# A change to a kernel

A Trainium2 kernel in raw Bass. Each change is traced through the code before it is run; then its result is given, and at the end why.

## The inputs

From the reference program:

~~~python
kernel_name = 'mk_xattn_ffn_d1_seqx_r4_7eadc7'
~~~

The reference program's inputs, by name, type and shape:

~~~text
x: float32 [2, 512, 1024]
ctx_4096: float32 [2, 1024, 1024]
L0_xattn_x1_scale: float32 [1]
L0_xattn_x1_zp: float32 [1]
L0_xattn_x2_scale: float32 [1]
L0_xattn_x2_zp: float32 [1]
L0_ffn_rmsnorm_weight: float32 [1024]
L0_ffn_Wg: float32 [2752, 1024]
L0_ffn_Wu: float32 [2752, 1024]
L0_ffn_Wd: float32 [1024, 2752]
~~~

## The kernel

This version passes the check below.

~~~python
from contextlib import ExitStack
import concourse.bass as bass
from concourse import mybir
ALU = mybir.AluOpType
ACT = mybir.ActivationFunctionType
F32 = mybir.dt.float32
F16 = mybir.dt.float16
BF16 = mybir.dt.bfloat16
AX_X = mybir.AxisListType.X
P = 128
BANK = 512
MAGIC = float(3 * 2 ** 22)
TAG = float(0x6600)
TAG_VALUE = 1536.0
Q_MAX8 = 255.0
CENTRE = 128.0
Q_MAX7 = 127.0
SCALE_MIN = 1e-8
LN_EPS = 1e-5
RMS_EPS = 1e-6
def xattn_ffn_kernel(nc, x, ctx_in, x1_scale, x1_zp, x2_scale, x2_zp, rms_w, w_gate, w_up, w_down, out):
    BATCH, S, D = x.shape
    SK = ctx_in.shape[1]
    I = w_gate.shape[0]
    T = BATCH * S
    TT = T // P
    TB = S // P
    KD = D // P
    KS = SK // P
    IT = -(-I // P)
    I_LAST = I - (IT - 1) * P
    HALF = T // 2
    HT = TT // 2
    STEP = 4
    LOOPS = 4
    IL = STEP * LOOPS
    ITAIL = IT - IL
    assert BATCH == 2 and T == 2 * BANK and D == 2 * BANK and KS == KD == 2 * LOOPS and ITAIL == 6
    x_rows = x.rearrange("b s d -> (b s) d")
    out_rows = out.rearrange("b s d -> (b s) d")
    x1_dram = nc.dram_tensor("x1_scratch", [T, D], F32, kind="Internal").ap()
    with ExitStack() as ctx:
        def sb(name, shape, dt):
            return ctx.enter_context(nc.sbuf_tensor(name, shape, dt))
        def sem(name):
            return ctx.enter_context(nc.semaphore(name))
        hidden = sb("hidden", [P, IT, T], F32)
        wdT = sb("wdT", [P, IT, D], BF16)
        qT = sb("qT", [P, KD, T], BF16)
        w_stage = sb("w_stage", [P, 2, 2, D], F32)
        wT = sb("wT", [P, ITAIL, 2, KD, P], BF16)
        s_rows = sb("s_rows", [P, T], F32)
        gate_buf = sb("gate_buf", [P, T], F32)
        part_max = sb("part_max", [P, T], F32)
        ident16 = sb("ident16", [P, P], F16)
        ident32 = sb("ident32", [P, P], F32)
        ones32 = sb("ones32", [P, P], F32)
        ones16 = sb("ones16", [P, P], BF16)
        spread = sb("spread", [P, 2, P], F32)
        prm = sb("prm", [P, 4], F32)
        cst = sb("cst", [P, 10], F32)
        ln_stat = sb("ln_stat", [P, 4 * TT, 6], F32)
        mv1 = sb("mv1", [P, TT, 2], F32)
        mv2 = sb("mv2", [P, TT, 2], F32)
        ln_a = sb("ln_a", [P, TT], F32)
        ln_b = sb("ln_b", [P, TT], F32)
        ln_t = sb("ln_t", [P, 4, TT], F32)
        row_term = sb("row_term", [P, TT], F32)
        norm2 = sb("norm2", [P, 5, TT], F32)
        s_act = sb("s_act", [P, TT], F32)
        q_scale = sb("q_scale", [P, TT], F32)
        w_amax = sb("w_amax", [P, STEP, 2], F32)
        w_scale = sb("w_scale", [P, ITAIL, 2], F32)
        w_inv = sb("w_inv", [P, STEP, 2], F32)
        d_amax = sb("d_amax", [P, 2], F32)
        d_scale = sb("d_scale", [P, KD], F32)
        d_inv = sb("d_inv", [P, 2], F32)
        m2 = sb("m2", [P, 3, TT], F32)
        s2 = sb("s2", [P, TT], F32)
        x_t = [hidden[:, t, :] for t in range(TT)]
        ctx_stage = [hidden[:, TT + k, :] for k in range(KS)]
        flat = hidden[:, :, :].rearrange("p i t -> p (i t)")
        d_stage = [flat[:, (IL + 3 * s) * T:(IL + 3 * s) * T + IT * P] for s in range(2)]
        ctx_q = [wdT[:, n, :] for n in range(BATCH * KS)]
        aT = [wdT[:, BATCH * KS + t, :].rearrange("p (k t) -> p k t", k=KD) for t in range(TB)]
        aT += [hidden[:, IL + 3 + t // 2, :].bitcast(BF16)[:, t % 2 * D:(t % 2 + 1) * D].rearrange("p (k t) -> p k t", k=KD)
               for t in range(TB)]
        rms_b = wdT[:, BATCH * KS + 4:BATCH * KS + 6, :].rearrange("p a d -> p (a d)").bitcast(F32)
        def word_slot(s):
            return wT[:, s, :, :, :].rearrange("p a k i -> p (a k i)").bitcast(F32)
        stage = [[w_stage[:, s, n, :] for n in range(2)] for s in range(2)]
        stage += [[word_slot(2 * s + n) for n in range(2)] for s in range(1, 3)]
        stage_pair = [w_stage[:, 0, :, :], w_stage[:, 1, :, :]] + [
            wT[:, 2 * s:2 * s + 2, :, :, :].rearrange("p s a k i -> p (s a k i)").bitcast(F32)
            .rearrange("p (n d) -> p n d", n=2) for s in range(1, 3)]
        ln_buf = [word_slot(2 + s) for s in range(4)]
        x1_buf = [word_slot(4), word_slot(5)]
        col_term = [gate_buf, part_max]
        q2 = [wT[:, 2 * s:2 * s + 2, :, :, :].rearrange("p s a k i -> p (s a k) i")[:, 0:IT, :]
              for s in range(2)]
        y_buf = [word_slot(4), word_slot(5)]
        d_rows = w_stage[:, 0, 0, :]
        h_max = w_stage[:, 0, 1, 0:HALF]
        spread4 = w_stage[:, 0, 1, HALF:2 * HALF].rearrange("p (n i) -> p n i", n=HT)
        x1_back = [w_stage[:, 1, s, :] for s in range(2)]
        def low_halves(words):
            return words.bitcast(F16).rearrange("p (n two) -> p n two", two=2)[:, :, 0]
        acc = ctx.enter_context(nc.psum_tensor("acc", [P, 4, BANK], F32))
        tp = ctx.enter_context(nc.psum_tensor("tp", [P, 4, 2 * BANK], F16))
        acc_pair = [acc[:, 2 * s:2 * s + 2, :].rearrange("p a n -> p (a n)") for s in range(2)]
        tp32 = [tp[:, s, :].bitcast(F32) for s in range(4)]
        prm_in, rms_in = sem("prm_in"), sem("rms_in")
        x_in = [sem(f"x_in{t}") for t in range(TT)]
        ctx_ld = [sem(f"ctx_ld{k}") for k in range(KS)]
        w_in = [sem(f"w_in{s}") for s in range(STEP)]
        d_in = [sem(f"d_in{s}") for s in range(2)]
        x1_in = [sem(f"x1_in{s}") for s in range(2)]
        x1_stored, out_stored = sem("x1_stored"), [sem(f"out_stored{s}") for s in range(2)]
        ident_made, prm_step, cst_made = sem("ident_made"), sem("prm_step"), sem("cst_made")
        row_stat, row_aggr, ln1_step, ln1_root = sem("row_stat"), sem("row_aggr"), sem("ln1_step"), sem("ln1_root")
        a_scaled, a_rounded, a_turned, a_made = sem("a_scaled"), sem("a_rounded"), sem("a_turned"), sem("a_made")
        c_scaled, c_rounded, c_made = sem("c_scaled"), sem("c_rounded"), sem("c_made")
        attn_mm, rows_summed, col_made = sem("attn_mm"), sem("rows_summed"), sem("col_made")
        row_made, xr_made, xc_made, x1_made = sem("row_made"), sem("xr_made"), sem("xc_made"), sem("x1_made")
        q_step, ln2_stat, ln2_root, q_coef = sem("q_step"), sem("ln2_stat"), sem("ln2_root"), sem("q_coef")
        yw_made, yw_maxed = sem("yw_made"), sem("yw_maxed")
        q_rounded, q_turned, q_made = sem("q_rounded"), sem("q_turned"), sem("q_made")
        w_maxed, w_scaled, w_coef = sem("w_maxed"), sem("w_scaled"), sem("w_coef")
        w_rounded = [sem("wg_rounded"), sem("wu_rounded")]
        w_turned = [sem("wg_turned"), sem("wu_turned")]
        w_made = [sem("wg_made"), sem("wu_made")]
        pad_zeroed, d_padded = sem("pad_zeroed"), sem("d_padded")
        d_maxed, d_scaled, d_coef, d_rounded = sem("d_maxed"), sem("d_scaled"), sem("d_coef"), sem("d_rounded")
        d_turned, d_made = sem("d_turned"), sem("d_made")
        gate_mm, up_mm, gate_lin, gate_act, h_made = sem("gate_mm"), sem("up_mm"), sem("gate_lin"), sem("gate_act"), sem("h_made")
        part_maxed, h_maxed, h_turned, m2_step = sem("part_maxed"), sem("h_maxed"), sem("h_turned"), sem("m2_step")
        r_spread, r_made, h_scaled, q2_made = sem("r_spread"), sem("r_made"), sem("h_scaled"), sem("q2_made")
        ds_spread, ds_turned, ds_made = sem("ds_spread"), sem("ds_turned"), sem("ds_made")
        pool_met = sem("pool_met")
        down_mm, y_made, out_made = sem("down_mm"), sem("y_made"), sem("out_made")
        order = [("turn_a", t) for t in range(6)] + [("row_sum", 0), ("turn_a", 6), ("turn_a", 7), ("row_sum", 1)]
        order += [("col_sum", 0), ("attn", 0), ("attn", 1), ("attn", 2), ("col_sum", 1)]
        for t in range(3, TT):
            order += [("attn", t), ("turn_q", t - 3)]
        order += [("turn_q", TT - 3), ("turn_q", TT - 2), ("turn_q", TT - 1)]
        in_acc = [s for s in order if s[0] in ("col_sum", "attn")]
        place = {s: n for n, s in enumerate(in_acc)}
        block = ctx.enter_context(nc.Block())
        @block.sync
        def _(sp):
            for n, s in enumerate((x1_scale, x1_zp, x2_scale, x2_zp)):
                sp.dma_start(prm[:, n:n + 1], s.rearrange("(a n) -> a n", a=1).to_broadcast([P, 1])).then_inc(prm_in, 16)
            for t in range(TT):
                sp.dma_start(x_t[t], x_rows[t * P:(t + 1) * P, :]).then_inc(x_in[t], 16)
            for b in range(BATCH):
                for k in range(KS):
                    if b > 0:
                        sp.wait_ge(c_made, k + 1)
                    sp.dma_start(ctx_stage[k], ctx_in[b, k * P:(k + 1) * P, :]).then_inc(ctx_ld[k], 16)
                if b == 0:
                    sp.dma_start(rms_b, rms_w.rearrange("(a d) -> a d", a=1).to_broadcast([P, D])).then_inc(rms_in, 16)
            def load_w(i, slot, rows=P):
                for n, w in enumerate((w_gate, w_up)):
                    src = w[bass.ds(i * P, rows), :]
                    sp.dma_start(stage[slot][n][0:rows, :], src).then_inc(w_in[slot], 16)
            def load_w_after(turned, i, slot, rows=P):
                for n in range(2):
                    sp.wait_ge(w_turned[n], turned)
                load_w(i, slot, rows)
            def load_d(j, slot):
                sp.dma_start(d_stage[slot][:, 0:I], w_down[bass.ds(j * P, P), :]).then_inc(d_in[slot], 16)
            load_w(0, 0)
            load_w(1, 1)
            load_d(0, 0)
            for t in range(TT):
                sp.wait_ge(x1_made, t + 1)
                sp.dma_start(x1_dram[t * P:(t + 1) * P, :], x_t[t]).then_inc(x1_stored, 16)
            load_d(1, 1)
            sp.wait_ge(q_turned, TT)
            load_w(2, 2)
            load_w(3, 3)
            with sp.Fori(1, LOOPS) as n:
                for c in range(STEP):
                    i = n * STEP + c
                    load_w_after(i - STEP + 1, i, c)
                    if c % 2:
                        j = n * 2 + c // 2
                        sp.wait_ge(d_turned, j * 3 - 3)
                        load_d(j, c // 2)
            for i in range(IL, IT):
                load_w_after(i - STEP + 1 if i < IL + 2 else i - 1, i, i % 2, P if i < IT - 1 else I_LAST)
            def load_x1(t):
                if t >= 2:
                    sp.wait_ge(out_made, t - 1)
                sp.dma_start(x1_back[t % 2], x1_dram[t * P:(t + 1) * P, :]).then_inc(x1_in[t % 2], 16)
            sp.wait_ge(x1_stored, 16 * TT)
            for n in range(2):
                sp.wait_ge(w_turned[n], IT)
            load_x1(0)
            load_x1(1)
            for t in range(TT):
                sp.wait_ge(out_made, t + 1)
                sp.dma_start(out_rows[t * P:(t + 1) * P, :], y_buf[t % 2]).then_inc(out_stored[t % 2], 16)
                if t + 2 < TT:
                    load_x1(t + 2)
            for s in range(2):
                sp.wait_ge(out_stored[s], 16 * TT // 2)
        @block.gpsimd
        def _(pool):
            pool.memset(ident16[:, :], 0.0).then_inc(ident_made, 1)
            pool.memset(ident32[:, :], 0.0).then_inc(ident_made, 1)
            pool.memset(ones32[:, :], 1.0).then_inc(ident_made, 1)
            pool.memset(ones16[:, :], 1.0).then_inc(ident_made, 1)
            pool.wait_ge(ident_made, 4)
            for m in (ident16, ident32):
                pool.affine_select(out=m[:, :], in_=m[:, :], compare_op=ALU.not_equal, fill=1.0, base=0,
                                   pattern=[[-1, P]], channel_multiplier=1).then_inc(ident_made, 1)
            for s in range(2):
                pool.memset(d_stage[s][:, I:IT * P], MAGIC + TAG).then_inc(d_padded, 1)
            def finish_ctx(n):
                pool.wait_ge(c_rounded, n + 1)
                pool.tensor_scalar(ctx_q[n], ctx_stage[n % KS], -(MAGIC + CENTRE), 1.0, ALU.add, ALU.mult)\
                    .then_inc(c_made, 1)
            def add_row_term(t):
                pool.wait_ge(row_made, t // TB + 1)
                pool.wait_ge(a_scaled, t + 1)
                pool.tensor_scalar(x_t[t], x_t[t], row_term[:, t:t + 1], 1.0, ALU.add, ALU.mult).then_inc(xr_made, 1)
            def add_col_term(t):
                pool.wait_ge(col_made, t // TB + 1)
                pool.wait_ge(xr_made, t + 1)
                pool.tensor_tensor(x_t[t], x_t[t], col_term[t // TB][:, :], ALU.add).then_inc(xc_made, 1)
            for k in range(KS):
                finish_ctx(k)
                if k % 2:
                    add_row_term(k // 2)
            for k in range(KS):
                if k % 2 == 0:
                    add_col_term(k // 2)
                finish_ctx(KS + k)
            for t in range(TB, TT):
                add_row_term(t)
            for t in range(TB, TT):
                add_col_term(t)
            def round_up_weights(i, slot):
                pool.wait_ge(w_coef, i + 1)
                pool.sem_inc(pool_met, 1)
                pool.tensor_scalar(stage[slot][1], stage[slot][1], w_inv[:, slot, 1:2], MAGIC + TAG,
                                   ALU.mult, ALU.add).then_inc(w_rounded[1], 1)
            def round_down_weights(j, slot):
                pool.wait_ge(d_coef, j + 1)
                pool.sem_inc(pool_met, 1)
                pool.tensor_scalar(d_stage[slot][:, 0:I], d_stage[slot][:, 0:I], d_inv[:, slot:slot + 1], MAGIC + TAG,
                                   ALU.mult, ALU.add).then_inc(d_rounded, 1)
            def body(n):
                for c in range(STEP):
                    if c % 2 == 0:
                        round_down_weights(n * 2 + c // 2, c // 2)
                    round_up_weights(n * STEP + c + 2, (c + 2) % STEP)
            round_up_weights(0, 0)
            round_up_weights(1, 1)
            body(0)
            with pool.Fori(1, LOOPS) as n:
                body(n)
            for i in range(IL + 2, IT - 1):
                round_up_weights(i, i % 2)
                if i == IT - 3:
                    for n in range(2):
                        pool.wait_ge(w_turned[n], i + 1)
                    pool.memset(w_stage[I_LAST:P, i % 2, :, :], 0.0).then_inc(pad_zeroed, 1)
                    pool.wait_ge(pad_zeroed, 1)
            round_up_weights(IT - 1, (IT - 1) % 2)
            for t in range(TT):
                pool.wait_ge(y_made, t + 1)
                pool.wait_ge(x1_in[t % 2], 16 * (t // 2 + 1))
                pool.tensor_tensor(y_buf[t % 2], y_buf[t % 2], x1_back[t % 2], ALU.add).then_inc(out_made, 1)
        @block.scalar
        def _(act):
            def roots(b):
                act.wait_ge(ln1_step, 8 * b + 1)
                t0, t1 = b * TB, (b + 1) * TB
                nc.scalar.activation(ln_t[:, 1, t0:t1], ln_t[:, 0, t0:t1], ACT.Sqrt).then_inc(ln1_root, 1)
            def scale_a(t):
                act.wait_ge(ln1_step, 8 * (t // TB) + 8)
                if t >= 4:
                    act.wait_ge(a_turned, t - 3)
                nc.scalar.activation(ln_buf[t % 4], x_t[t], ACT.Relu, bias=ln_b[:, t:t + 1],
                                     scale=ln_a[:, t:t + 1]).then_inc(a_scaled, 1)
            def scale_ctx(n):
                act.wait_ge(ctx_ld[n % KS], 16 * (n // KS + 1))
                nc.scalar.activation(ctx_stage[n % KS], ctx_stage[n % KS], ACT.Relu, bias=prm[:, 3:4],
                                     scale=cst[:, 1:2]).then_inc(c_scaled, 1)
            def read_row_sums(b):
                act.wait_ge(rows_summed, b + 1)
                nc.scalar.activation(row_term[:, b * TB:(b + 1) * TB], tp32[3][:, b * TB:(b + 1) * TB], ACT.Copy,
                                     scale=cst[:, 8:9]).then_inc(row_made, 1)
            def read_col_sum(b):
                n = place["col_sum", b]
                act.wait_ge(attn_mm, n + 1)
                nc.scalar.activation(col_term[b][:, :], acc_pair[n % 2], ACT.Identity, bias=cst[:, 7:8],
                                     scale=cst[:, 5:6]).then_inc(col_made, 1)
            def root2(t):
                act.wait_ge(ln2_stat, t + 1)
                nc.scalar.activation(norm2[:, 1, t:t + 1], norm2[:, 0, t:t + 1], ACT.Sqrt).then_inc(ln2_root, 1)
            def round_q(t):
                act.wait_ge(q_coef, t + 1)
                nc.scalar.activation(x1_buf[t % 2], x1_buf[t % 2], ACT.Copy, bias=MAGIC + TAG,
                                     scale=q_scale[:, t:t + 1]).then_inc(q_rounded, 1)
            def finish_q(t):
                act.wait_ge(q_turned, t + 1)
                nc.scalar.activation(s_rows[:, t * P:(t + 1) * P], tp32[3][:, P:2 * P], ACT.Copy)
                nc.scalar.activation(qT[:, :, t * P:(t + 1) * P], tp[:, 2, :].rearrange("p (k t) -> p k t", k=KD),
                                     ACT.Copy, bias=-TAG_VALUE).then_inc(q_made, 1)
            def round_gate_weights(i, slot):
                act.wait_ge(w_coef, i + 1)
                nc.scalar.activation(stage[slot][0], stage[slot][0], ACT.Copy, bias=MAGIC + TAG,
                                     scale=w_inv[:, slot, 0:1]).then_inc(w_rounded[0], 1)
            def finish_w(i, n, slot, used):
                act.wait_ge(w_turned[n], i + 1)
                if used:
                    act.wait_ge((gate_mm, up_mm)[n], i - 1)
                nc.scalar.activation(wT[:, slot, n, :, :], tp[:, n, :].rearrange("p (k i) -> p k i", k=KD), ACT.Copy,
                                     bias=-TAG_VALUE).then_inc(w_made[n], 1)
            def finish_d(j, g):
                act.wait_ge(d_turned, j * 3 + (g + 1))
                k = min(8, IT - 8 * g)
                nc.scalar.activation(wdT[:, 8 * g:8 * g + k, bass.ds(j * P, P)],
                                     tp[:, 2 + g % 2, 0:k * P].rearrange("p (k i) -> p k i", k=k), ACT.Copy,
                                     bias=-TAG_VALUE).then_inc(d_made, 1)
            def silu(n, c0, c1):
                act.wait_ge(gate_lin, n + 1)
                nc.scalar.activation(gate_buf[:, c0:c1], gate_buf[:, c0:c1], ACT.Silu).then_inc(gate_act, 1)
            act.wait_ge(cst_made, 1)
            for b in range(BATCH):
                roots(b)
                for t in range(b * TB, (b + 1) * TB):
                    scale_a(t)
                    if b == 1 and t % 2:
                        scale_ctx((t - TB) // 2)
            for k in range(2, KS):
                scale_ctx(k)
                if k == 2:
                    read_row_sums(0)
                if k == 4:
                    read_row_sums(1)
            read_col_sum(0)
            for k in range(KS):
                if k == 5:
                    root2(0)
                scale_ctx(KS + k)
            for t in range(1, TT):
                root2(t)
                round_q(t - 1)
                if t == 1:
                    read_col_sum(1)
                finish_q(t - 1)
                if t == 5:
                    round_gate_weights(0, 0)
            round_q(TT - 1)
            finish_q(TT - 1)
            round_gate_weights(1, 1)
            finish_w(0, 0, 0, False)
            finish_w(0, 1, 0, False)
            def body(n, first):
                for c in range(STEP):
                    i = n * STEP + c
                    used = not (first and c == 0)
                    finish_w(i + 1, 0, (c + 1) % 2, used)
                    round_gate_weights(i + 2, (c + 2) % STEP)
                    silu(i, 0, T)
                    finish_w(i + 1, 1, (c + 1) % 2, used)
                    if c % 2 == 1:
                        for g in range(3):
                            finish_d(n * 2 + c // 2, g)
            body(0, True)
            with act.Fori(1, LOOPS) as n:
                body(n, False)
            for i in range(IL, IT):
                if i + 1 < IT:
                    finish_w(i + 1, 0, i + 1 - IL, i == IL)
                silu(i, (i % 2) * BANK, (i % 2 + 1) * BANK)
                if i + 1 < IT:
                    finish_w(i + 1, 1, i + 1 - IL, i == IL)
                if i + 2 < IT:
                    round_gate_weights(i + 2, i % 2)
            for n in range(IT, IT + ITAIL):
                silu(n, (n % 2) * BANK, (n % 2 + 1) * BANK)
            for j in range(KD):
                if j >= 2:
                    act.wait_ge(ds_turned, j - 1)
                nc.scalar.activation(spread[:, j % 2, :], ones32[:, :], ACT.Copy, scale=d_scale[:, j:j + 1])\
                    .then_inc(ds_spread, 1)
                if j % 4 == 3:
                    act.wait_ge(ds_turned, j + 1)
                    nc.scalar.activation(d_rows[:, (j - 3) * P:(j + 1) * P], tp32[3][:, :], ACT.Copy).then_inc(ds_made, 1)
        @block.vector
        def _(dve):
            prm_n = [0]
            def prm_link(ins):
                prm_n[0] += 1
                ins.then_inc(prm_step, 1)
                dve.wait_ge(prm_step, prm_n[0])
            dve.wait_ge(prm_in, 64)
            prm_link(nc.vector.reciprocal(cst[:, 0:1], prm[:, 0:1]))
            prm_link(nc.vector.reciprocal(cst[:, 1:2], prm[:, 2:3]))
            prm_link(nc.vector.tensor_tensor(cst[:, 2:3], prm[:, 0:1], prm[:, 2:3], ALU.mult))
            prm_link(nc.vector.tensor_scalar(cst[:, 3:4], prm[:, 1:2], -CENTRE, None, ALU.add))
            prm_link(nc.vector.tensor_scalar(cst[:, 4:5], prm[:, 3:4], -CENTRE, None, ALU.add))
            prm_link(nc.vector.scalar_tensor_tensor(out=cst[:, 5:6], in0=cst[:, 3:4], scalar=-1.0, in1=cst[:, 2:3],
                                                    op0=ALU.mult, op1=ALU.mult))
            prm_link(nc.vector.tensor_scalar(cst[:, 6:7], cst[:, 4:5], -float(SK), None, ALU.mult))
            prm_link(nc.vector.tensor_tensor(cst[:, 7:8], cst[:, 5:6], cst[:, 6:7], ALU.mult))
            nc.vector.scalar_tensor_tensor(out=cst[:, 8:9], in0=cst[:, 4:5], scalar=-1.0, in1=cst[:, 2:3],
                                           op0=ALU.mult, op1=ALU.mult).then_inc(cst_made, 1)
            def row_stats(n, dst, src):
                for h in range(2):
                    nc.vector.bn_stats(ln_stat[:, 2 * n + h, :], src[:, h * BANK:(h + 1) * BANK]).then_inc(row_stat, 1)
                dve.wait_ge(row_stat, 2 * n + 2)
                nc.vector.bn_aggr(dst, ln_stat[:, 2 * n:2 * n + 2, :].rearrange("p h s -> p (h s)")).then_inc(row_aggr, 1)
            def ln1(b):
                t0, t1 = b * TB, (b + 1) * TB
                v, mean = ln_t[:, 0, t0:t1], mv1[:, t0:t1, 0]
                root, r, e = ln_t[:, 1, t0:t1], ln_t[:, 2, t0:t1], ln_t[:, 3, t0:t1]
                done = [8 * b]
                def link(ins):
                    done[0] += 1
                    ins.then_inc(ln1_step, 1)
                    dve.wait_ge(ln1_step, done[0])
                for t in range(t0, t1):
                    dve.wait_ge(x_in[t], 16)
                    row_stats(t, mv1[:, t, :], x_t[t])
                dve.wait_ge(row_aggr, t1)
                link(nc.vector.tensor_scalar(v, mv1[:, t0:t1, 1], LN_EPS, None, ALU.add))
                dve.wait_ge(ln1_root, b + 1)
                link(nc.vector.reciprocal(r, root))
                link(nc.vector.tensor_tensor(e, r, r, ALU.mult))
                link(nc.vector.scalar_tensor_tensor(out=e, in0=e, scalar=-0.5, in1=v, op0=ALU.mult, op1=ALU.mult))
                link(nc.vector.scalar_tensor_tensor(out=e, in0=e, scalar=1.5, in1=r, op0=ALU.add, op1=ALU.mult))
                link(nc.vector.tensor_scalar(ln_a[:, t0:t1], e, cst[:, 0:1], None, ALU.mult))
                link(nc.vector.scalar_tensor_tensor(out=e, in0=ln_a[:, t0:t1], scalar=-1.0, in1=mean,
                                                    op0=ALU.mult, op1=ALU.mult))
                link(nc.vector.tensor_scalar(ln_b[:, t0:t1], e, prm[:, 1:2], None, ALU.add))
            def round_a(t):
                dve.wait_ge(a_scaled, t + 1)
                nc.vector.tensor_scalar(ln_buf[t % 4], ln_buf[t % 4], Q_MAX8, MAGIC + TAG - CENTRE, ALU.min, ALU.add)\
                    .then_inc(a_rounded, 1)
            def finish_a(t):
                dve.wait_ge(a_turned, t + 1)
                nc.vector.tensor_scalar(aT[t], tp[:, t % 2, :].rearrange("p (k t) -> p k t", k=KD), -TAG_VALUE, None,
                                        ALU.add).then_inc(a_made, 1)
            def round_ctx(n):
                dve.wait_ge(c_scaled, n + 1)
                nc.vector.tensor_scalar(ctx_stage[n % KS], ctx_stage[n % KS], Q_MAX8, MAGIC, ALU.min, ALU.add)\
                    .then_inc(c_rounded, 1)
            def ln2(t):
                p = t - 1
                if p >= 0:
                    factor, top, inv = (norm2[:, n, p:p + 1] for n in (3, 2, 4))
                    dve.wait_ge(ln2_root, t)
                    nc.vector.reciprocal(factor, norm2[:, 1, p:p + 1]).then_inc(q_step, 1)
                if t < TT:
                    dve.wait_ge(attn_mm, place["attn", t] + 1)
                    dve.wait_ge(xc_made, t + 1)
                    nc.vector.scalar_tensor_tensor(out=x_t[t], in0=acc_pair[place["attn", t] % 2], scalar=cst[:, 2:3],
                                                   in1=x_t[t], op0=ALU.mult, op1=ALU.add).then_inc(x1_made, 1)
                if p >= 0:
                    dve.wait_ge(q_step, 4 * p + 1)
                    dve.wait_ge(yw_maxed, t)
                    nc.vector.tensor_tensor(inv, top, factor, ALU.mult).then_inc(q_step, 1)
                if t < TT:
                    dve.wait_ge(x1_made, t + 1)
                    nc.vector.bn_stats(ln_stat[:, 2 * (TT + t), :], x_t[t][:, 0:BANK]).then_inc(row_stat, 1)
                if p >= 0:
                    dve.wait_ge(q_step, 4 * p + 2)
                    nc.vector.tensor_scalar(s_act[:, p:p + 1], inv, 1.0 / Q_MAX7, SCALE_MIN, ALU.mult, ALU.max)\
                        .then_inc(q_step, 1)
                if t < TT:
                    nc.vector.bn_stats(ln_stat[:, 2 * (TT + t) + 1, :], x_t[t][:, BANK:D]).then_inc(row_stat, 1)
                if p >= 0:
                    dve.wait_ge(q_step, 4 * p + 3)
                    nc.vector.reciprocal(inv, s_act[:, p:p + 1]).then_inc(q_step, 1)
                    if p >= 2:
                        dve.wait_ge(q_turned, p - 1)
                    nc.vector.tensor_scalar(spread[:, p % 2, :], ones32[:, :], s_act[:, p:p + 1], None, ALU.mult)
                if t < TT:
                    dve.wait_ge(row_stat, 2 * (TT + t) + 2)
                    nc.vector.bn_aggr(mv2[:, t, :], ln_stat[:, 2 * (TT + t):2 * (TT + t) + 2, :]
                                      .rearrange("p h s -> p (h s)")).then_inc(row_aggr, 1)
                if p >= 0:
                    dve.wait_ge(q_step, 4 * p + 4)
                    nc.vector.tensor_tensor(q_scale[:, p:p + 1], inv, factor, ALU.mult).then_inc(q_coef, 1)
                if t < TT:
                    dve.wait_ge(row_aggr, TT + t + 1)
                    nc.vector.tensor_scalar(norm2[:, 0, t:t + 1], mv2[:, t, 1:2], 1.0 + RMS_EPS, RMS_EPS * LN_EPS,
                                            ALU.mult, ALU.add).then_inc(ln2_stat, 1)
                    if t == 0:
                        dve.wait_ge(rms_in, 16)
                    if t >= 2:
                        dve.wait_ge(q_turned, t - 1)
                    nc.vector.scalar_tensor_tensor(out=x1_buf[t % 2], in0=x_t[t], scalar=mv2[:, t, 0:1], in1=rms_b,
                                                   op0=ALU.subtract, op1=ALU.mult).then_inc(yw_made, 1)
                    dve.wait_ge(yw_made, t + 1)
                    nc.vector.tensor_reduce(norm2[:, 2, t:t + 1], x1_buf[t % 2], AX_X, ALU.max,
                                            apply_absolute_value=True).then_inc(yw_maxed, 1)
            def weight_scales(i, slot, keep, in_count):
                dve.wait_ge(w_in[slot], in_count)
                nc.vector.tensor_reduce(w_amax[:, slot, :], stage_pair[slot], AX_X, ALU.max,
                                        apply_absolute_value=True).then_inc(w_maxed, 1)
                dve.wait_ge(w_maxed, i + 1)
                nc.vector.tensor_scalar(w_scale[:, keep, :], w_amax[:, slot, :], 1.0 / Q_MAX7, SCALE_MIN,
                                        ALU.mult, ALU.max).then_inc(w_scaled, 1)
                dve.wait_ge(w_scaled, i + 1)
                nc.vector.reciprocal(w_inv[:, slot, :], w_scale[:, keep, :]).then_inc(w_coef, 1)
            def down_scales(j, slot, in_count):
                dve.wait_ge(d_in[slot], in_count)
                nc.vector.tensor_reduce(d_amax[:, slot:slot + 1], d_stage[slot][:, 0:I], AX_X, ALU.max,
                                        apply_absolute_value=True).then_inc(d_maxed, 1)
                dve.wait_ge(d_maxed, j + 1)
                nc.vector.tensor_scalar(d_scale[:, bass.ds(j, 1)], d_amax[:, slot:slot + 1], 1.0 / Q_MAX7, SCALE_MIN,
                                        ALU.mult, ALU.max).then_inc(d_scaled, 1)
                nc.vector.tensor_scalar(d_amax[:, slot:slot + 1], d_amax[:, slot:slot + 1], 1.0 / Q_MAX7, SCALE_MIN,
                                        ALU.mult, ALU.max).then_inc(d_scaled, 1)
                dve.wait_ge(d_scaled, j * 2 + 2)
                nc.vector.reciprocal(d_inv[:, slot:slot + 1], d_amax[:, slot:slot + 1]).then_inc(d_coef, 1)
            def gate(n, keep, sums, c0, c1, t0, before):
                if before is not None:
                    dve.wait_ge(h_made, before)
                dve.wait_ge(gate_mm, n + 1)
                nc.vector.scalar_tensor_tensor(out=gate_buf[:, c0:c1], in0=sums, scalar=w_scale[:, keep, 0:1],
                                               in1=s_rows[:, t0:t0 + c1 - c0], op0=ALU.mult, op1=ALU.mult)\
                    .then_inc(gate_lin, 1)
            def up(n, keep, sums, c0, c1, dst):
                dve.wait_ge(up_mm, n + 1)
                dve.wait_ge(gate_act, n + 1)
                nc.vector.scalar_tensor_tensor(out=dst, in0=sums, scalar=w_scale[:, keep, 1:2], in1=gate_buf[:, c0:c1],
                                               op0=ALU.mult, op1=ALU.mult).then_inc(h_made, 1)
            ln1(0)
            for t in range(TB):
                round_a(t)
                if t > 0:
                    finish_a(t - 1)
            ln1(1)
            finish_a(TB - 1)
            for t in range(TB, TT):
                round_a(t)
                if t > TB:
                    finish_a(t - 1)
                if t % 2:
                    round_ctx((t - TB) // 2)
            finish_a(TT - 1)
            for k in range(2, KS + 5):
                round_ctx(k)
            ln2(0)
            for k in range(KS + 5, 2 * KS):
                round_ctx(k)
            for t in range(1, TT):
                ln2(t)
                if t == 3:
                    weight_scales(0, 0, 0, 32)
                if t == 4:
                    weight_scales(1, 1, 1, 32)
            ln2(TT)
            dve.wait_ge(x1_stored, 16 * TT)
            def body(n, first):
                for c in range(STEP):
                    i = n * STEP + c
                    weight_scales(i + 2, (c + 2) % STEP, (c + 2) % STEP, n * 32 + 32 * ((c + 2) // STEP + 1))
                    gate(i, c, acc_pair[0], 0, T, 0, None if first and c == 0 else i)
                    if c % 2 == 0:
                        down_scales(n * 2 + c // 2, c // 2, n * 16 + 16)
                    up(i, c, acc_pair[1], 0, T, hidden[:, bass.ds(i, 1), :].rearrange("p a t -> p (a t)"))
            body(0, True)
            with dve.Fori(1, LOOPS) as n:
                body(n, False)
            def piece_max(dst, tiles, t):
                return nc.vector.tensor_reduce(dst, hidden[:, tiles[0]:tiles[1], t * P:(t + 1) * P]
                                               .rearrange("p i t -> p t i"), AX_X, ALU.max, apply_absolute_value=True)
            def tail_gate(n):
                i = IL + (n - IL) % ITAIL
                p = n % 2
                gate(n, i - IL, acc[:, 2 * p, :], p * BANK, (p + 1) * BANK, (n - IL) // ITAIL * HALF,
                     max(IL, n - 1))
            def tail_up(n):
                i = IL + (n - IL) % ITAIL
                p, half = n % 2, (n - IL) // ITAIL
                up(n, i - IL, acc[:, 2 * p + 1, :], p * BANK, (p + 1) * BANK, hidden[:, i, half * HALF:(half + 1) * HALF])
            for i in range(IL, IT):
                tail_gate(i)
                if i + 2 < IT:
                    if i + 2 == IT - 1:
                        dve.wait_ge(pad_zeroed, 1)
                    weight_scales(i + 2, i % 2, i + 2 - IL, 32 * (LOOPS + (i + 2 - IL) // 2 + 1))
                if i >= IL + 2:
                    t = i - IL - 2
                    piece_max(part_max[:, t * P:(t + 1) * P], (0, IL), t).then_inc(part_maxed, 1)
                tail_up(i)
            def max_half0(t):
                piece_max(h_max[:, t * P:(t + 1) * P], (IL, IT), t).then_inc(part_maxed, 1)
            def hidden_coefs(half):
                t0, t1 = half * HT, (half + 1) * HT
                dve.wait_ge(h_turned, half + 1)
                nc.vector.tensor_reduce(m2[:, 0, t0:t1], tp32[2].rearrange("p (n i) -> p n i", n=HT), AX_X, ALU.max)\
                    .then_inc(m2_step, 1)
                dve.wait_ge(m2_step, 4 * half + 1)
                nc.vector.tensor_tensor(m2[:, 1, t0:t1], m2[:, 0, t0:t1], s_act[:, t0:t1], ALU.mult).then_inc(m2_step, 1)
                dve.wait_ge(m2_step, 4 * half + 2)
                nc.vector.tensor_scalar(s2[:, t0:t1], m2[:, 1, t0:t1], 1.0 / Q_MAX7, SCALE_MIN, ALU.mult, ALU.max)\
                    .then_inc(m2_step, 1)
                dve.wait_ge(m2_step, 4 * half + 3)
                nc.vector.reciprocal(m2[:, 2, t0:t1], s2[:, t0:t1]).then_inc(m2_step, 1)
                dve.wait_ge(m2_step, 4 * half + 4)
                nc.vector.tensor_tensor(m2[:, 0, t0:t1], m2[:, 2, t0:t1], s_act[:, t0:t1], ALU.mult).then_inc(part_maxed, 1)
                coef_n = 8 + 5 * half + 1
                dve.wait_ge(part_maxed, coef_n)
                for t in range(HT):
                    nc.vector.tensor_scalar(spread4[:, t, :], ones32[:, :], m2[:, 0, t0 + t:t0 + t + 1], None, ALU.mult)\
                        .then_inc(r_spread, 1)
            def scale_hidden(t):
                dve.wait_ge(r_made, t // HT + 1)
                h = hidden[:, :, t * P:(t + 1) * P]
                r = tp32[t // HT][:, t % HT * P:(t % HT + 1) * P].rearrange("p (a t) -> p a t", a=1).to_broadcast([P, IT, P])
                nc.vector.tensor_tensor(h, h, r, ALU.mult).then_inc(h_scaled, 1)
            def round_hidden(t):
                dve.wait_ge(h_scaled, t + 1)
                if t < 2:
                    dve.wait_ge(up_mm, IT + 2 * (t + 1))
                else:
                    dve.wait_ge(down_mm, t - 1)
                nc.vector.tensor_scalar(q2[t % 2], hidden[:, :, t * P:(t + 1) * P], MAGIC, MAGIC, ALU.add, ALU.subtract)\
                    .then_inc(q2_made, 1)
            for n in range(2):
                dve.wait_ge(w_turned[n], IT)
            dve.wait_ge(h_made, IT)
            max_half0(0)
            max_half0(1)
            tail_gate(IT)
            max_half0(2)
            max_half0(3)
            dve.wait_ge(part_maxed, 8)
            nc.vector.tensor_tensor(h_max, h_max, part_max[:, 0:HALF], ALU.max).then_inc(h_maxed, 1)
            tail_up(IT)
            tail_gate(IT + 1)
            tail_up(IT + 1)
            tail_gate(IT + 2)
            hidden_coefs(0)
            tail_up(IT + 2)
            tail_gate(IT + 3)
            tail_up(IT + 3)
            scale_hidden(0)
            tail_gate(IT + 4)
            tail_up(IT + 4)
            round_hidden(0)
            tail_gate(IT + 5)
            tail_up(IT + 5)
            scale_hidden(1)
            round_hidden(1)
            def max_half1(t):
                piece_max(h_max[:, t * P:(t + 1) * P], (0, IT), HT + t).then_inc(part_maxed, 1)
            def finish(t):
                dve.wait_ge(down_mm, t + 1)
                if t == 0:
                    dve.wait_ge(ds_made, 2)
                if t >= 2:
                    dve.wait_ge(out_stored[t % 2], 16 * (t // 2))
                nc.vector.scalar_tensor_tensor(out=y_buf[t % 2], in0=acc_pair[t % 2], scalar=s2[:, t:t + 1], in1=d_rows,
                                               op0=ALU.mult, op1=ALU.mult).then_inc(y_made, 1)
            for t in range(TT):
                if t == 0:
                    dve.wait_ge(h_turned, 1)
                    dve.wait_ge(h_made, IT + ITAIL)
                    max_half1(0)
                    max_half1(1)
                if t == 1:
                    max_half1(2)
                    max_half1(3)
                    dve.wait_ge(part_maxed, 8 + 1 + 4)
                    nc.vector.tensor_copy(h_max[:, 0:1], h_max[:, 0:1]).then_inc(h_maxed, 1)
                finish(t)
                if t + 2 < TT:
                    scale_hidden(t + 2)
                    round_hidden(t + 2)
                if t == 1:
                    hidden_coefs(1)
        @block.tensor
        def _(pe):
            def turn(dst, words, count):
                v = low_halves(words)
                for k in range(count):
                    last = nc.tensor.transpose(dst[:, k * P:(k + 1) * P], v[:, k * P:(k + 1) * P], ident16[:, :])
                return last
            def turn_a(t):
                pe.wait_ge(a_rounded, t + 1)
                if t >= 2:
                    pe.wait_ge(a_made, t - 1)
                turn(tp[:, t % 2, :], ln_buf[t % 4], KD).then_inc(a_turned, 1)
            def free_pair(n):
                if n >= 2:
                    what, m = in_acc[n - 2]
                    pe.wait_ge({"col_sum": col_made, "attn": x1_made}[what], m + 1)
            def row_sum(b):
                pe.wait_ge(a_made, (b + 1) * TB)
                if b > 0:
                    pe.wait_ge(row_made, b)
                for t in range(b * TB, (b + 1) * TB):
                    for k in range(KD):
                        last = nc.tensor.matmul(tp32[3][:, t:t + 1], aT[t][:, k, :], ones16[:, 0:1],
                                                start=(k == 0), stop=(k == KD - 1))
                last.then_inc(rows_summed, 1)
            def col_sum(b):
                n = place["col_sum", b]
                free_pair(n)
                for k in range(KS):
                    pe.wait_ge(c_made, b * KS + k + 1)
                    for h in range(2):
                        last = nc.tensor.matmul(acc[:, 2 * (n % 2) + h, :], ones16[:, :],
                                                ctx_q[b * KS + k][:, h * BANK:(h + 1) * BANK],
                                                start=(k == 0), stop=(k == KS - 1))
                last.then_inc(attn_mm, 1)
            def attn(t):
                b, n = t // TB, place["attn", t]
                free_pair(n)
                for k in range(KD):
                    for h in range(2):
                        last = nc.tensor.matmul(acc[:, 2 * (n % 2) + h, :], aT[t][:, k, :],
                                                ctx_q[b * KS + k][:, h * BANK:(h + 1) * BANK],
                                                start=(k == 0), stop=(k == KD - 1))
                last.then_inc(attn_mm, 1)
            def turn_q(t):
                pe.wait_ge(q_rounded, t + 1)
                if t >= 1:
                    pe.wait_ge(q_made, t)
                else:
                    pe.wait_ge(row_made, BATCH)
                turn(tp[:, 2, :], x1_buf[t % 2], KD)
                nc.tensor.transpose(tp32[3][:, P:2 * P], spread[:, t % 2, :], ident32[:, :]).then_inc(q_turned, 1)
            def turn_w(i, n, slot, first=False):
                pe.wait_ge(w_rounded[n], i + 1)
                if not first:
                    pe.wait_ge(w_made[n], i)
                turn(tp[:, n, :], stage[slot][n], KD).then_inc(w_turned[n], 1)
            def turn_d(j, g, slot, first):
                if g == 0:
                    pe.wait_ge(d_rounded, j + 1)
                if g == 2:
                    pe.wait_ge(d_made, j * 3 + 1)
                elif not first:
                    pe.wait_ge(d_made, j * 3 - 1 + 1 * (g == 0))
                k = min(8, IT - 8 * g)
                turn(tp[:, 2 + g % 2, :], d_stage[slot][:, 8 * g * P:(8 * g + k) * P], k).then_inc(d_turned, 1)
            def product(bank, i_slot, n, h, inc):
                for k in range(KD):
                    last = nc.tensor.matmul(acc[:, bank, :], wT[:, i_slot, n, k, :], qT[:, k, h * BANK:(h + 1) * BANK],
                                            start=(k == 0), stop=(k == KD - 1))
                if inc is not None:
                    last.then_inc(inc, 1)
            pe.wait_ge(ident_made, 6)
            steps = {"turn_a": turn_a, "row_sum": row_sum, "col_sum": col_sum, "attn": attn, "turn_q": turn_q}
            for what, n in order:
                if (what, n) == ("turn_q", TT - 2):
                    turn_w(0, 0, 0, True)
                    turn_w(0, 1, 0, True)
                steps[what](n)
            pe.wait_ge(q_made, TT)
            def body(n, first):
                for c in range(STEP):
                    i = n * STEP + c
                    next_slot = (c + 1) % STEP
                    turn_w(i + 1, 0, next_slot)
                    pe.wait_ge(w_made[0], i + 1)
                    if not (first and c == 0):
                        pe.wait_ge(gate_lin, i)
                    product(0, c % 2, 0, 0, None)
                    product(1, c % 2, 0, 1, gate_mm)
                    if c % 2:
                        turn_d(n * 2 + c // 2, 0, c // 2, first and c == 1)
                    turn_w(i + 1, 1, next_slot)
                    pe.wait_ge(w_made[1], i + 1)
                    if not (first and c == 0):
                        pe.wait_ge(h_made, i)
                    if c % 2:
                        turn_d(n * 2 + c // 2, 1, c // 2, first and c == 1)
                    product(2, c % 2, 1, 0, None)
                    product(3, c % 2, 1, 1, up_mm)
                    if c % 2:
                        turn_d(n * 2 + c // 2, 2, c // 2, False)
            body(0, True)
            with pe.Fori(1, LOOPS) as n:
                body(n, False)
            for n in range(IL, IT + ITAIL):
                i, half = IL + (n - IL) % ITAIL, (n - IL) // ITAIL
                if half == 0 and i + 1 < IT:
                    turn_w(i + 1, 0, (i + 1) % 2)
                if half == 0:
                    pe.wait_ge(w_made[0], i + 1)
                pe.wait_ge(gate_lin, n - 1 if n > IL + 1 else IL)
                if n <= IL + 1:
                    pe.wait_ge(h_made, IL)
                product(2 * (n % 2), i - IL, 0, half, gate_mm)
                if half == 0 and i + 1 < IT:
                    turn_w(i + 1, 1, (i + 1) % 2)
                if half == 0:
                    pe.wait_ge(w_made[1], i + 1)
                pe.wait_ge(h_made, n - 1 if n > IL + 1 else IL)
                product(2 * (n % 2) + 1, i - IL, 1, half, up_mm)
                if n == IT + 1:
                    pe.wait_ge(h_maxed, 1)
                    for t in range(HT):
                        last = nc.tensor.transpose(tp32[2][:, t * P:(t + 1) * P], h_max[:, t * P:(t + 1) * P], ident32[:, :])
                    last.then_inc(h_turned, 1)
                if n == IT + 3:
                    pe.wait_ge(r_spread, HT)
                    for t in range(HT):
                        last = nc.tensor.transpose(tp32[0][:, t * P:(t + 1) * P], spread4[:, t, :], ident32[:, :])
                    last.then_inc(r_made, 1)
            def down(t, p):
                pe.wait_ge(q2_made, t + 1)
                for k in range(IT):
                    for h in range(2):
                        last = nc.tensor.matmul(acc[:, 2 * p + h, :], q2[p][:, k, :], wdT[:, k, h * BANK:(h + 1) * BANK],
                                                start=(k == 0), stop=(k == IT - 1))
                last.then_inc(down_mm, 1)
            pe.wait_ge(h_made, IT + ITAIL)
            pe.wait_ge(d_made, 3 * KD)
            down(0, 0)
            for j in range(KD):
                pe.wait_ge(ds_spread, j + 1)
                if j == KD // 2:
                    pe.wait_ge(ds_made, 1)
                nc.tensor.transpose(tp32[3][:, (j % 4) * P:(j % 4 + 1) * P], spread[:, j % 2, :], ident32[:, :])\
                    .then_inc(ds_turned, 1)
            down(1, 1)
            pe.wait_ge(h_maxed, 2)
            for t in range(HT):
                last = nc.tensor.transpose(tp32[2][:, t * P:(t + 1) * P], h_max[:, t * P:(t + 1) * P], ident32[:, :])
            last.then_inc(h_turned, 1)
            pe.wait_ge(y_made, 1)
            down(2, 0)
            pe.wait_ge(r_spread, 2 * HT)
            for t in range(HT):
                last = nc.tensor.transpose(tp32[1][:, t * P:(t + 1) * P], spread4[:, t, :], ident32[:, :])
            last.then_inc(r_made, 1)
            pe.wait_ge(y_made, 2)
            down(3, 1)
            with pe.Fori(2, TT // 2) as n:
                for p in range(2):
                    pe.wait_ge(y_made, n * 2 + p - 1)
                    down(n * 2 + p, p)
_INS = ["x", "ctx_4096", "L0_xattn_x1_scale", "L0_xattn_x1_zp", "L0_xattn_x2_scale", "L0_xattn_x2_zp",
        "L0_ffn_rmsnorm_weight", "L0_ffn_Wg", "L0_ffn_Wu", "L0_ffn_Wd"]
def kernel(**inputs):
    import numpy as np
    import concourse.bacc as bacc
    from concourse.bass_utils import run_bass_kernel_spmd
    nc = bacc.Bacc("TRN2", target_bir_lowering=False, num_devices=1)
    arrays, args = {}, []
    for name in _INS:
        a = np.ascontiguousarray(inputs[name])
        arrays[f"in_{name}"] = a
        args.append(nc.dram_tensor(f"in_{name}", a.shape, mybir.dt.from_np(a.dtype), kind="ExternalInput").ap())
    shape = arrays["in_x"].shape
    args.append(nc.dram_tensor("out_0", shape, F32, kind="ExternalOutput").ap())
    xattn_ffn_kernel(nc, *args)
    r = run_bass_kernel_spmd(nc, [arrays], core_ids=[0])
    return r.results[0]["out_0"]
~~~

## The check

Each version is built for the chip and then run in the instruction-level simulator with its race detector on. The run must end, and the outputs must be finite and agree with the reference within bounds. A version can fail by a data race, a semaphore race, a deadlock, NaN or inf, wrong values, a read of memory that it has not written, or a refusal by the build. The simulator fills memory that was never written with NaN and refuses most reads of bytes that still belong to an earlier tile. The race detector takes semaphore waits and drains, with what follows from them, as order. Queue order serves between TensorE's matmuls and transposes, except in the row-tile case below; on another engine it does not order a compute instruction's write after an earlier compute instruction's read, whatever the distance. It also counts as data races, when nothing orders them, two engines on one PSUM bank and 32-partition quadrant, reads included; two matmuls from different row tiles of one tiling mode into one bank and quadrant; and two Pool instructions in which different Q7 cores both read or both write the same 16 partitions, the cores being counted from each operand's start partition. A wait on an engine's compute instruction covers its earlier compute instructions. Most reads of SBUF or PSUM bytes last written under another tensor's name are refused, padding included.

## Change 1, to the kernel above

~~~diff
--- before.py
+++ after.py
@@ -188,7 +188,7 @@
                         sp.wait_ge(d_turned, j * 3 - 3)
                         load_d(j, c // 2)
             for i in range(IL, IT):
-                load_w_after(i - STEP + 1 if i < IL + 2 else i - 1, i, i % 2, P if i < IT - 1 else I_LAST)
+                load_w_after(i - STEP + 1, i, i % STEP, P if i < IT - 1 else I_LAST)
             def load_x1(t):
                 if t >= 2:
                     sp.wait_ge(out_made, t - 1)
@@ -262,13 +262,13 @@
             with pool.Fori(1, LOOPS) as n:
                 body(n)
             for i in range(IL + 2, IT - 1):
-                round_up_weights(i, i % 2)
+                round_up_weights(i, i % STEP)
                 if i == IT - 3:
                     for n in range(2):
-                        pool.wait_ge(w_turned[n], i + 1)
-                    pool.memset(w_stage[I_LAST:P, i % 2, :, :], 0.0).then_inc(pad_zeroed, 1)
+                        pool.wait_ge(w_turned[n], IT - STEP)
+                    pool.memset(w_stage[I_LAST:P, (IT - 1) % STEP, :, :], 0.0).then_inc(pad_zeroed, 1)
                     pool.wait_ge(pad_zeroed, 1)
-            round_up_weights(IT - 1, (IT - 1) % 2)
+            round_up_weights(IT - 1, (IT - 1) % STEP)
             for t in range(TT):
                 pool.wait_ge(y_made, t + 1)
                 pool.wait_ge(x1_in[t % 2], 16 * (t // 2 + 1))
@@ -381,7 +381,7 @@
                 if i + 1 < IT:
                     finish_w(i + 1, 1, i + 1 - IL, i == IL)
                 if i + 2 < IT:
-                    round_gate_weights(i + 2, i % 2)
+                    round_gate_weights(i + 2, (i + 2) % STEP)
             for n in range(IT, IT + ITAIL):
                 silu(n, (n % 2) * BANK, (n % 2 + 1) * BANK)
             for j in range(KD):
@@ -588,7 +588,7 @@
                 if i + 2 < IT:
                     if i + 2 == IT - 1:
                         dve.wait_ge(pad_zeroed, 1)
-                    weight_scales(i + 2, i % 2, i + 2 - IL, 32 * (LOOPS + (i + 2 - IL) // 2 + 1))
+                    weight_scales(i + 2, (i + 2) % STEP, i + 2 - IL, 32 * ((i + 2) // STEP + 1))
                 if i >= IL + 2:
                     t = i - IL - 2
                     piece_max(part_max[:, t * P:(t + 1) * P], (0, IL), t).then_inc(part_maxed, 1)
@@ -788,7 +788,7 @@
             for n in range(IL, IT + ITAIL):
                 i, half = IL + (n - IL) % ITAIL, (n - IL) // ITAIL
                 if half == 0 and i + 1 < IT:
-                    turn_w(i + 1, 0, (i + 1) % 2)
+                    turn_w(i + 1, 0, (i + 1) % STEP)
                 if half == 0:
                     pe.wait_ge(w_made[0], i + 1)
                 pe.wait_ge(gate_lin, n - 1 if n > IL + 1 else IL)
@@ -796,7 +796,7 @@
                     pe.wait_ge(h_made, IL)
                 product(2 * (n % 2), i - IL, 0, half, gate_mm)
                 if half == 0 and i + 1 < IT:
-                    turn_w(i + 1, 1, (i + 1) % 2)
+                    turn_w(i + 1, 1, (i + 1) % STEP)
                 if half == 0:
                     pe.wait_ge(w_made[1], i + 1)
                 pe.wait_ge(h_made, n - 1 if n > IL + 1 else IL)
~~~

### Trace

1. Hunks, in order (IL=16, IT=22, STEP=4, ITAIL=6).
- SP tail: `load_w_after` loads tile i into slot `i % STEP` after `w_turned >= i-3`; tiles 18, 19 move to `stage[2]`, `stage[3]`, semaphores `w_in[2]`, `w_in[3]`.
- Pool tail: `round_up_weights` uses slot `i % STEP`; the pad memset waits on `w_turned >= IT - STEP` = 18 and clears slot `21 % 4` = 1.
- Pool last tile: slot 1.
- ACT tail: `round_gate_weights(i+2, (i+2) % 4)`.
- DVE tail: `weight_scales` slot `(i+2) % 4`, count `32*((i+2)//4+1)` on `w_in`.
- PE tail: both `turn_w(i+1, n, (i+1) % 4)`.

2. Where the stage slots live. `stage[0]`, `stage[1]` are in `w_stage`. `stage += [[word_slot(2 * s + n) for n in range(2)] for s in range(1, 3)]` gives stage[2] = wT slots 2 (gate), 3 (up); stage[3] = wT slots 4 (gate), 5 (up). Each `word_slot(s)` is all of `wT[:, s]`, 2*8*128 bf16 = 4096 bytes, covering both `wT[:, s, 0]` and `wT[:, s, 1]`.

3. Slot table after the change: tile 16→0, 17→1, 18→2, 19→3, 20→0, 21→1. SP waits `w_turned >= i-3`: 13, 14, 15, 16, 17, 18. Tile 18 waits for 15, meaning tile 14 (previous user of slot 2) is turned. Tile 19 waits for 16, tile 15 turned. Tile 20 waits 17 (tile 16), tile 21 waits 18 (tile 17). The stage-to-stage reuse is closed by these waits.

4. `w_in` counts. Each `load_w` adds 32 on its slot. After the loop each slot has 4 loads, 128. Tiles 16..19 bring slots 0..3 to 160; tiles 20, 21 bring slots 0, 1 to 192. DVE waits: tile 18: 32*(4+1)=160; 19: 160; 20: 32*6=192; 21: 192. They match. Could the wait for 160 on slot 0 (tile 16) be met by tile 20's increments? Tile 20 is issued after `w_turned >= 17`, which follows tile 16's scale, so no.

5. The pad memset. At i = 19 Pool waits `w_turned >= 18` for both, so tile 17's reads of slot 1 are complete. It writes partitions I_LAST..127, and the DMA of tile 21 writes 0..I_LAST-1: disjoint. DVE still waits `pad_zeroed` before tile 21's scales. Can PE reach turn 18 without Pool? Tile 17's rounding came earlier in Pool's loop body, so that wait is met.

6. The finished weights in the tail. ACT: `finish_w(i + 1, n, i + 1 - IL, i == IL)` writes `wT[:, slot, n]`: tile 17→wT 1, 18→wT 2, 19→wT 3, 20→wT 4, 21→wT 5. In the loop only wT 0 and 1 held finished weights (`(c + 1) % 2`), which is why wT 2..5 could serve as stage. The old tail used `i % 2` and left wT 2..5 to the finished tiles. Now tile 18's raw words sit in wT 2 (gate) and wT 3 (up), and tile 19's in wT 4, 5. Do the finished writes collide with staged words still in use?

7. Tile 18, finished into wT 2. `finish_w(18, 0, 2)` waits `w_turned[0] >= 19`: `turn_w(18, 0, 2)` has read all of wT 2. The DMA, DVE's reduce and ACT's rounding of wT 2 precede that through `w_in`, `w_coef`, `w_rounded[0]`. The write to `wT[:, 2, 0]` is ordered. `finish_w(18, 1, 2)` waits `w_turned[1] >= 19`; on PE the up turn follows the gate turn, and a wait on an engine's compute instruction covers its earlier compute instructions. wT 2 closes.

8. Tile 19, finished into wT 3, the up stage of tile 18. `finish_w(19, 0, 3)` waits `w_turned[0] >= 20`. PE order: n=16: turn(17,0), turn(17,1); n=17: turn(18,0), turn(18,1); n=18: turn(19,0). `turn_w(18, 1, 2)`, the last reader of wT 3, is earlier on PE than turn(19,0), so the wait covers it. Pool's in-place rounding of wT 3 is before it through `w_rounded[1] >= 19`. Closed.

9. Tile 20 into wT 4, gate stage of tile 19: `finish_w(20, 0, 4)` waits `w_turned[0] >= 21`, after turn(19,0) and turn(19,1). Tile 21 into wT 5, up stage of tile 19: waits `w_turned[0] >= 22`, later than turn(19,1). Both ordered. Since `stage[3]` for tile 19 is wT 4/5 and tile 19 finishes into wT 3, no finished write lands on a staged tile not yet turned.

10. The reverse: can a DMA overwrite finished weights? Loads into wT 2..5 are only tiles 18 and 19. Each finished write to wT 2..5 follows turn 18 or 19 of those bytes, which follow `w_in` for that load through `weight_scales`. wT 3: load 18 → scales → turn(18,1) → finish 19. wT 4/5: load 19 → turn 19 → finish 20, 21. No later load targets slots 2, 3. Are finished tiles in wT 0, 1 touched? No load goes there.

11. Loads 18, 19 against earlier users of wT 2..5. Tile 14's words: DVE reduce, ACT and Pool rounding, PE turns, all before `w_turned[n] >= 15` for both n. Tile 15 likewise at 16. `ln_buf` and `x1_buf` were ended by `q_turned >= TT` earlier on SP.

12. `w_amax`, `w_inv` have STEP slots, so slot 2, 3 indices are in range. `w_inv[:, 2]` for tile 18 was last read by ACT and Pool when rounding tile 14; DVE's write waits `w_in[2] >= 160`, which follows `w_turned >= 15`, which follows those roundings. `w_amax[:, slot]` was read by DVE's own tensor_scalar, waited on through `w_scaled`. `w_scale` keep `i + 2 - IL` = 2..5 is unchanged; keep 2 for tile 18 is written after `tail_gate(16)`, whose wait `h_made >= 16` covers `up(14)` and `up(15)`.

13. Later users. `q2[0]` is wT 0..1, `q2[1]` wT 2..3, guarded by `up_mm >= IT + 2*(t+1)`; `y_buf` is wT 4, 5 after `down_mm`. These follow every turn on PE. `h_max`, `spread4`, `d_rows`, `x1_back` in `w_stage` follow `w_turned >= IT`; slot 0 last holds tile 20 and slot 1 tile 21, the same as before.

14. Deadlock. Every SP wait is equal or lower than before (18: 15 for 17; 19: 16 for 18; 20: 17 for 19; 21: 18 for 20), the Pool wait drops from 20 to 18, and the DVE counts match the loads. All engines agree on the slot: ACT (i+2)%4, Pool i%4, PE (i+1)%4; tile 17 is slot 1 under both schemes, matching the loop's last body. Pool neighbours of the memset: `round_up_weights(19)` now works in wT 5, the memset in `w_stage`; `wait_ge(pad_zeroed, 1)` follows it, and it is issued at the same place as in the passing code, with less overlap of bytes than before.

15. Weighing. No fault was found. The riskiest new access is `finish_w(19, 0, 3)` writing wT 3 over tile 18's staged up words; `act.wait_ge(w_turned[n], i + 1)` at 20 closes it, since turn(18,1) is earlier on PE. The version is expected to pass.

Verdict before the run: it passes the check (chance of passing: 88 in 100).

### Result

The version failed with a data race.

~~~text
RaceCondition: Serialization hazard (Pool instruction with Q7 core 4 writing SBUF partitions 64-79 then Pool instruction with Q7 core 0 writing SBUF partitions 64-79): the earlier instruction is Pool instruction #73 and engine Pool is only synchronized with Pool instructions through #71 when the current instruction issues; two Q7 cores both reading, or both writing, the same 16 SBUF partitions at the same time can corrupt data and hang the Pool engine (seen on trn2 hardware). Make the Pool engine wait for the earlier instruction's completion before it issues the current one.
Earlier instruction:
I-429 :  PL TensorScalarPtr out=[dt.float32@wT_set+5120:[[6144, 128], [1, 1024]]] in=[dt.float32@wT_set+5120:[[6144, 128], [1, 1024]], dt.float32@w_inv_set+7:[[8, 128], [1, 1]], 12609024] op0=AluOpType.mult reverse0=False op1=AluOpType.add reverse1=False apply_transpose=False is_tensor_scalar_addr=False is_scalar_tensor_tensor=False is_tensor_tensor_scan=False negate_second_output=False  update:S[wu_rounded]++1
Current instruction:
I-432 :  PL Memset wait:S[wu_turned]>=18 out=[dt.float32@w_stage_set+264192:[[4096, 64], [1, 2048]]] mode=Const constant=0  update:S[pad_zeroed]++1
~~~

## Trying a fix

The earlier instruction is `round_up_weights(19, 3)`: `wT_set+5120` is `word_slot(5)` and `w_inv_set+7` is slot 3's up factor. It starts at partition 0, so core 4 writes 64-79. The current one is the pad `memset`; it starts at partition 64 (`I_LAST`), so core 0 writes 64-79, in other bytes but the same partitions. The old wait, `w_turned[n] >= i + 1` = 20, followed `turn_w(19, 1)`, which waits for `w_rounded[1] >= 20`, so it also covered this rounding. The change to `IT - STEP` = 18 reaches back only to tile 17. A repair that keeps the memset on Pool behind this rounding must make Pool wait for its own rounding of tile 19. `w_rounded[1] >= i + 1` before the memset supplies just that and keeps the earlier turn wait. No other Pool compute instruction starts off partition 0.

~~~diff
--- before.py
+++ after.py
@@ -267,4 +267,5 @@
                     for n in range(2):
                         pool.wait_ge(w_turned[n], IT - STEP)
+                    pool.wait_ge(w_rounded[1], i + 1)
                     pool.memset(w_stage[I_LAST:P, (IT - 1) % STEP, :, :], 0.0).then_inc(pad_zeroed, 1)
                     pool.wait_ge(pad_zeroed, 1)
~~~

Rounding of tile i raises `w_rounded[1]` to i + 1, so 20 means that tile 19's rounding, and Pool's earlier instructions, have completed. Only Pool raises this semaphore, and tile 20 is rounded after the wait, so no increment races it. Rounding 19 is issued before the memset and needs nothing from it, so no cycle arises. `pad_zeroed` already orders the next rounding. The remaining risk is a hidden fault in the moved stage slots; their waits recount clean. Chance of passing: 93 in 100.

The patched version passed the check.

The run confirms that the wait orders the memset after tile 19's rounding, and the check finds no second fault; the patched version was not run on a chip. The patch cures the fault. It gives up only the overlap of the memset with that rounding and with tile 18's, which the wait for 18 did not cover either. The new slots stay, and Pool need not wait for PE to turn tile 19. Restoring `i + 1` in the `w_turned` wait would also order the pair, but waits for those turns too.

## Why change 1 failed

The rule comes from the check: two Pool instructions in which different Q7 cores both read or, as here, both write the same 16 partitions need a wait that follows the earlier one's completion, or an explicit drain, even when the bytes are disjoint. Before the change PE's turn of tile 19 carried that order to the memset. The message reports corruption and hangs seen on trn2, so a chip is at risk (the version was not run on one). The Trainium skill, GPSIMD Engine Reference, confirms that consecutive Pool instructions are no barrier.

The trace in hindsight. Step 14 visited the pair and closed it wrongly: "it is issued at the same place as in the passing code, with less overlap of bytes than before". It tested byte overlap, while the check's Pool rule concerns partitions and Q7 cores. It also leaned on the passing code, although the same step noted that the wait "drops from 20 to 18".

Step 5 checked the new wait only against "tile 17's reads of slot 1" and did not ask what else the old value ordered. The printed `pe.wait_ge(w_rounded[n], i + 1)` in `turn_w` would have shown it, and `pad_zeroed` orders only what follows the memset. The slot and `w_in` counts of steps 3, 4 and 7 to 10 recount correctly; step 15's "No fault was found" missed this one. The patched version keeps those slots and adds one wait.

To carry over. When a wait in front of a Pool instruction is lowered, list every earlier Pool instruction whose completion the old value implied. If an operand of the instruction starts at another partition than an operand of such a neighbour, and both read or both write the same 16 partitions through different Q7 cores, as a pad memset from `I_LAST` does, Pool needs a wait that follows the neighbour's completion, or an explicit drain, even when the bytes are disjoint.
